# A change to a kernel

A Trainium2 kernel in raw Bass. Each change is traced through the code before it is run; then its result is given, and at the end why.

## The reference

~~~python
import numpy as np
import jax
import jax.numpy as jnp
def _softmax(x, axis=-1):
    return jax.nn.softmax(x, axis=axis)
def _gelu(x):
    return jax.nn.gelu(x, approximate=True)
def _silu(x):
    return jax.nn.silu(x)
def _sigmoid(x):
    return jax.nn.sigmoid(x)
def _layernorm(x, axis=-1, eps=1e-05):
    m = jnp.mean(x, axis=axis, keepdims=True)
    v = jnp.var(x, axis=axis, keepdims=True)
    return (x - m) / jnp.sqrt(v + eps)
def _scatter_add(tgt, idx, src, axis=0):
    return tgt.at[idx].add(src)
def _segment_sum(src, seg, n):
    return jax.ops.segment_sum(src, seg, n)
kernel_name = 'mk_seq_preln_d1_jaxref_r8_2949f0'
def setup_inputs(seed: int=0):
    np.random.seed(seed)
    _w = jnp.asarray
    def _L0_attn_setup():
        import jax, jax.numpy as jnp
        import numpy as np
        N_HEAD = 16
        key = jax.random.key(seed)
        k1, k2, k3 = jax.random.split(key, 3)
        B, T, C = (2, 256, 256)
        x = jax.random.normal(k1, (B, T, C), dtype=jnp.float32)
        w_attn = jax.random.normal(k2, (C, 3 * C), dtype=jnp.float32) * (1.0 / np.sqrt(C))
        w_proj = jax.random.normal(k3, (C, C), dtype=jnp.float32) * (1.0 / np.sqrt(C))
        return {'x': x, 'w_attn': w_attn, 'w_proj': w_proj}
    _L0_attn_in = _L0_attn_setup()
    def _L0_ffn_setup():
        import jax, jax.numpy as jnp
        import numpy as np
        B, S, D = (2, 256, 256)
        E, I, TOPK = (64, 96, 8)
        M = B * S
        CAP = 2 * (M * TOPK) // E
        def _moe(x, router_weight, gate_proj, up_proj, down_proj):
            b, s, d = x.shape
            xf = x.reshape(-1, d)
            m = xf.shape[0]
            logits = xf @ router_weight
            probs = jax.nn.softmax(logits.astype(jnp.float32), axis=-1)
            topw, topi = jax.lax.top_k(probs, TOPK)
            topw = topw / topw.sum(axis=-1, keepdims=True)
            flat_e = topi.reshape(-1)
            flat_w = topw.reshape(-1).astype(x.dtype)
            order = jnp.argsort(flat_e)
            se = flat_e[order]
            tok = order // TOPK
            counts = jax.ops.segment_sum(jnp.ones_like(flat_e), flat_e, num_segments=E)
            starts = jnp.cumsum(counts) - counts
            pos = jnp.arange(m * TOPK) - starts[se]
            valid = pos < CAP
            posc = jnp.minimum(pos, CAP - 1)
            xe = jnp.zeros((E, CAP, d), x.dtype).at[se, pos].set(xf[tok], mode='drop')
            h = jax.nn.silu(jnp.einsum('ecd,edi->eci', xe, gate_proj)) * jnp.einsum('ecd,edi->eci', xe, up_proj)
            ye = jnp.einsum('eci,eid->ecd', h, down_proj)
            contrib = jnp.where(valid[:, None], ye[se, posc], 0.0) * flat_w[order][:, None]
            out = jnp.zeros((m, d), x.dtype).at[tok].add(contrib)
            return out.reshape(b, s, d)
        key = jax.random.key(seed)
        k0, k1, k2, k3, k4 = jax.random.split(key, 5)
        return {'x': jax.random.normal(k0, (B, S, D), jnp.float32), 'router_weight': jax.random.normal(k1, (D, E), jnp.float32) * 0.02, 'gate_proj': jax.random.normal(k2, (E, D, I), jnp.float32) * 0.02, 'up_proj': jax.random.normal(k3, (E, D, I), jnp.float32) * 0.02, 'down_proj': jax.random.normal(k4, (E, I, D), jnp.float32) * 0.02}
    _L0_ffn_in = _L0_ffn_setup()
    _d = {'L0_attn_x': _L0_attn_in['x'], 'L0_attn_w_attn': _L0_attn_in['w_attn'], 'L0_attn_w_proj': _L0_attn_in['w_proj'], 'L0_ffn_router_weight': _L0_ffn_in['router_weight'], 'L0_ffn_gate_proj': _L0_ffn_in['gate_proj'], 'L0_ffn_up_proj': _L0_ffn_in['up_proj'], 'L0_ffn_down_proj': _L0_ffn_in['down_proj']}
    _x0 = _d['L0_attn_x']
    _d['L0_attn_x'] = jax.random.normal(jax.random.fold_in(jax.random.key(seed), 1), (8, 512, 256), dtype=_x0.dtype)
    del _x0
    return _d
def reference(L0_attn_x, L0_attn_w_attn, L0_attn_w_proj, L0_ffn_router_weight, L0_ffn_gate_proj, L0_ffn_up_proj, L0_ffn_down_proj):
    def _L0_attn_ref(x, w_attn, w_proj):
        import jax, jax.numpy as jnp
        import numpy as np
        N_HEAD = 16
        B, T, C = x.shape
        H = N_HEAD
        D = C // H
        qkv = x @ w_attn
        q, k, v = jnp.split(qkv, 3, axis=-1)
        q = q.reshape(B, T, H, D).transpose(0, 2, 1, 3)
        k = k.reshape(B, T, H, D).transpose(0, 2, 1, 3)
        v = v.reshape(B, T, H, D).transpose(0, 2, 1, 3)
        scale = 1.0 / np.sqrt(D).astype(np.float32)
        att = jnp.einsum('bhqd,bhkd->bhqk', q, k) * scale
        causal = jnp.tril(jnp.ones((T, T), dtype=bool))
        att = jnp.where(causal[None, None, :, :], att, jnp.float32(-jnp.inf))
        att = jax.nn.softmax(att, axis=-1)
        y = jnp.einsum('bhqk,bhkd->bhqd', att, v)
        y = y.transpose(0, 2, 1, 3).reshape(B, T, C)
        return y @ w_proj
    def _L0_ffn_ref(x, router_weight, gate_proj, up_proj, down_proj):
        import jax, jax.numpy as jnp
        import numpy as np
        B, S, D = (2, 256, 256)
        E, I, TOPK = (64, 96, 8)
        M = B * S
        CAP = 2 * (M * TOPK) // E
        def _moe(x, router_weight, gate_proj, up_proj, down_proj):
            b, s, d = x.shape
            xf = x.reshape(-1, d)
            m = xf.shape[0]
            logits = xf @ router_weight
            probs = jax.nn.softmax(logits.astype(jnp.float32), axis=-1)
            topw, topi = jax.lax.top_k(probs, TOPK)
            topw = topw / topw.sum(axis=-1, keepdims=True)
            flat_e = topi.reshape(-1)
            flat_w = topw.reshape(-1).astype(x.dtype)
            order = jnp.argsort(flat_e)
            se = flat_e[order]
            tok = order // TOPK
            counts = jax.ops.segment_sum(jnp.ones_like(flat_e), flat_e, num_segments=E)
            starts = jnp.cumsum(counts) - counts
            pos = jnp.arange(m * TOPK) - starts[se]
            valid = pos < CAP
            posc = jnp.minimum(pos, CAP - 1)
            xe = jnp.zeros((E, CAP, d), x.dtype).at[se, pos].set(xf[tok], mode='drop')
            h = jax.nn.silu(jnp.einsum('ecd,edi->eci', xe, gate_proj)) * jnp.einsum('ecd,edi->eci', xe, up_proj)
            ye = jnp.einsum('eci,eid->ecd', h, down_proj)
            contrib = jnp.where(valid[:, None], ye[se, posc], 0.0) * flat_w[order][:, None]
            out = jnp.zeros((m, d), x.dtype).at[tok].add(contrib)
            return out.reshape(b, s, d)
        return _moe(x, router_weight, gate_proj, up_proj, down_proj)
    x = L0_attn_x
    x = x + _L0_attn_ref(_layernorm(x, axis=-1), L0_attn_w_attn, L0_attn_w_proj)
    x = x + _L0_ffn_ref(_layernorm(x, axis=-1), L0_ffn_router_weight, L0_ffn_gate_proj, L0_ffn_up_proj, L0_ffn_down_proj)
    return x
_drawn_inputs = setup_inputs
def setup_inputs(seed=0):
    import zlib
    import numpy as np
    out = dict(_drawn_inputs(seed))
    spreads = {}
    factors = {'L0_ffn_router_weight': 8.0,
     'L0_ffn_gate_proj': 8.0,
     'L0_ffn_up_proj': 8.0,
     'L0_ffn_down_proj': 8.0}
    for name, (base, spread) in spreads.items():
        noise = np.random.default_rng([zlib.crc32(name.encode()), seed]).standard_normal(out[name].shape)
        drawn = base * np.exp(spread * noise) if base else spread * noise
        out[name] = jnp.asarray(drawn.astype(out[name].dtype))
    for name, factor in factors.items():
        out[name] = (out[name] * factor).astype(out[name].dtype)
    return out
~~~

## The kernel

This version passes the check below. Parts that the changes do not touch are left out, as marked.

~~~python
from contextlib import ExitStack
import concourse.bass as bass
from concourse import mybir
ALU = mybir.AluOpType
ACT = mybir.ActivationFunctionType
AX = mybir.AxisListType
F32 = mybir.dt.float32
BF16 = mybir.dt.bfloat16
I32 = mybir.dt.int32
U32 = mybir.dt.uint32
P = 128
B = 8
T = 512
C = 256
H = 16
D = 16
E = 64
I = 96
TOPK = 8
CAP = 128
N = B * T
TT = T // P
CC = C // P
GH = 4
NG = H // GH
ROWW = C + E
EPS = 1e-5
SCALE = 0.25
NEG = -1e30
QPART = (0, 0, 0, 1, 1, 2)
KPART = (0, 1, 2, 0, 1, 0)
KROWS = D * len(QPART)
MROWS = KROWS + 3
PAIRS = H // 2
LAG = PAIRS // 2
FILLS = (((0, 3, 0),), ((0, 2, 0), (0, 0, 384)), ((1, 3, 0),), ((1, 2, 0), (1, 0, 384)), ((0, 1, 0), (1, 1, 256)))
FP = len(FILLS)
NF = FP * PAIRS
MAXIMA = 4 * H
MBANKS = 3
ST_AT = {0: 0, 1: 512, 3: 896, 2: 1024}
PW = 1280
KB_OF_PART = ((0, 3), (1, 2))
def due(eng, sem, per, b, k, apart=None):
    if isinstance(b, int):
        if per * b + k > 0:
            eng.wait_ge(sem, per * b + k)
        return
    eng.wait_ge(sem, b * per + k)
    if apart is not None:
        eng.sem_inc(apart, 1)
def before(n):
    return n - MBANKS if n >= MBANKS else max(m for m in range(NF) if m % MBANKS == n) - NF
def maxima_by(n):
    pair, f = divmod(n, len(FILLS))
    return 8 * pair + sum(len(x) for x in FILLS[:f + 1])
def attention(nc, x, w_attn, w_proj, w_router, parts_d, acc0, acc1, table_d, maskT_d):
    x_v = x.rearrange("b (t p) c -> b p t c", p=P)
    acc0_v = acc0[0:N, :].rearrange("(b t p) c -> b p t c", t=TT, p=P)
    table_v = table_d.rearrange("(b t p) c -> b p t c", t=TT, p=P)
    with ExitStack() as ctx:
        def sb(name, shape, dt=F32):
            return ctx.enter_context(nc.sbuf_tensor(name, shape, dt))
        def sem(name):
            return ctx.enter_context(nc.semaphore(name))
# ... lines 66 to 81 left out
        rstd1 = sb("rstd1", [P, TT])
# ... lines 83 to 102 left out
        rstd2 = sb("rstd2", [P, TT])
        row = sb("row", [P, TT, ROWW])
# ... lines 105 to 112 left out
        wsum = sb("wsum", [P, TT])
        winv = sb("winv", [P, TT])
        chosenT = sb("chosenT", [P, T], BF16)
        ps_max = [ctx.enter_context(nc.psum_tensor(f"ps_max{n}", [P, T], F32)) for n in range(MBANKS)]
        ps_exp = [ctx.enter_context(nc.psum_tensor(f"ps_exp{n}", [P, T], F32)) for n in range(2)]
        ps_pv = ctx.enter_context(nc.psum_tensor("ps_pv", [P, T], F32))
        ps_jobs = [ctx.enter_context(nc.psum_tensor(f"ps_job{n}", [P, T], F32)) for n in range(2)]
        s_w = sem("weights_in")
        s_passed = sem("passed")
        s_zero = sem("zeros_ready")
        s_const = sem("consts_ready")
# ... lines 124 to 175 left out
        s_top = sem("topk_steps")
        s_ex = sem("router_exp_ready")
        s_rowst = sem("table_stored")
        s_ch_mm = sem("chosenT_in_psum")
        s_ch = sem("chosenT_ready")
        s_chst = sem("chosenT_stored")
        JOBS = [
            (0, 0, "yT", 0, -2), (0, 2, "yT", 1, -2), (0, 4, "npT", 3, -1),
            (1, 0, "proj", 0, -2), (1, 2, "proj", 1, -2), (1, 3, "xnT", 0, 1), (1, 4, "xnT", 1, 1),
# ... lines 185 to 191 left out
        ACT_AT = {
# ... lines 193 to 203 left out
            (7, 1): [("v", 1, 1)], (7, 4): [("ch", 0, -2)],
        }
        DVE_AT = {
            (0, 0): [("stat1", 0, 1), ("stat1", 1, 1)], (0, 1): [("stat1", 2, 1), ("stat1", 3, 1)],
            (0, 2): [("aggr1", 0, 1), ("neg0", 3, -1), ("neg1", 3, -1)],
            (0, 3): [("neg2", 3, -1), ("neg3", 3, -1)],
            (1, 0): [("shift1", 0, 1)], (1, 1): [("proj", 0, -2)], (1, 3): [("proj", 1, -2)],
            (2, 0): [("neg0", 0, 0), ("neg1", 0, 0)], (2, 1): [("neg2", 0, 0), ("neg3", 0, 0)],
            (2, 2): [("qk", 0, 1)], (2, 3): [("stat2", 0, -2), ("stat2", 1, -2)],
            (2, 4): [("stat2", 2, -2), ("stat2", 3, -2)],
            (3, 0): [("qk", 1, 1)], (3, 1): [("aggr2", 0, -2)], (3, 2): [("qk", 2, 1)], (3, 3): [("shift2", 0, -2)],
            (4, 0): [("qk", 3, 1), ("neg0", 1, 0)], (4, 1): [("neg1", 1, 0), ("neg2", 1, 0), ("neg3", 1, 0)],
            (5, 3): [("top8", 0, -2)], (5, 4): [("cut", 0, -2)],
            (6, 0): [("neg0", 2, 0), ("neg1", 2, 0)], (6, 1): [("neg2", 2, 0), ("neg3", 2, 0)],
            (6, 2): [("choose", 0, -2)], (6, 4): [("o", 0, -1)],
            (7, 0): [("o", 1, -1)], (7, 1): [("w0", 0, -2), ("w1", 0, -2)], (7, 2): [("o", 2, -1), ("w2", 0, -2)],
            (7, 3): [("o", 3, -1), ("w3", 0, -2)],
        }
        POOL_AT = {
            (0, 3): [("rstd1", 0, 1)], (3, 0): [("part3", 0, 1)], (3, 2): [("rstd2", 0, -2), ("part3", 1, 1)],
            (4, 0): [("part3", 2, 1)], (4, 2): [("part3", 3, 1)],
        }
        TAKEN = {"xnT": (s_xnT, 2), "qk": (s_rest, 4), "v": (s_v, 2), "npT": (s_npT, 4), "o": (s_y, 4),
                 "yT": (s_yT, 2), "proj": (s_x2, 2), "x2T": (s_x2T, 2), "lg": (s_lg, 1), "ch": (s_ch, 1)}
        BANK = {(name, k): n % 2 for n, (_, _, name, k, _) in enumerate(JOBS)}
        def there(rep, off):
            return 0 <= rep + off < B
        def expo(i, rep, p):
            if p < LAG:
                return (i - 1, (rep - 1) % 2, 2 * (p + LAG)) if there(rep, -1) else None
            return (i, rep % 2, 2 * (p - LAG)) if there(rep, 0) else None
        def walk(eng, body):
            for i in range(-1, 3):
                body(i, i)
            with eng.Fori(3, B - 2, 2) as i:
                body(i, 3)
                body(i + 1, 4)
            for i in range(B - 1, B + 2):
                body(i, i)
        block = ctx.enter_context(nc.Block())
        @block.sync
        def _(sp):
            def body(i, rep):
                on = lambda off: 0 <= rep + off < B
                def negmax_rows(b, par, g):
                    due(sp, s_npT, NG, b, g + 1)
                    for n in range(3):
                        sp.dma_start(Qs[par][KROWS + n:KROWS + n + 1, GH * g:GH * g + GH, :],
                                     npT[GH * n:GH * n + GH, :]).then_inc(s_nrow[g], 16)
                if on(1):
                    due(sp, s_xn, TT, i, TT)
                    sp.dma_start(xa[:, :, :], x_v[i + 1]).then_inc(s_xa, 16)
                if on(-1):
                    negmax_rows(i - 1, (rep - 1) % 2, 3)
                if on(-2):
                    due(sp, s_x2, 2, i - 3, 2)
                    sp.dma_start(xb[:, :, :], x_v[i - 2]).then_inc(s_xb, 16)
                if on(-2):
                    due(sp, s_x2, 2, i - 2, 2)
                    sp.dma_start(acc0_v[i - 2], x2[:, :, :]).then_inc(s_x2st, 16)
                if on(0):
                    negmax_rows(i, rep % 2, 0)
                if on(1):
                    due(sp, s_p3, 4, i + 1, 4)
                    for n in range(3):
                        sp.dma_start(parts_d[i + 1, n].rearrange("(g p) t -> p g t", p=P),
                                     part[n][:, :, :]).then_inc(s_pst, 16)
                if on(0):
                    negmax_rows(i, rep % 2, 1)
                if on(1):
                    due(sp, s_pst, 48, i + 1, 48, apart=s_passed)
                    par = (rep + 1) % 2
                    for half in range(2):
                        if on(-1) and half == 0:
                            due(sp, s_sT, NF, i - 1, NF)
                        if on(0) and half == 1:
                            due(sp, s_s, NF, i, NF // 2 + 1)
                        h0 = half * H // 2
                        for st, off, which in ((Ks, C, KPART), (Qs, 0, QPART)):
                            for n, m in enumerate(which):
                                src = parts_d[i + 1, m, off:off + C, :].rearrange("(h d) t -> d h t", d=D)
                                sp.dma_start(st[par][D * n:D * n + D, h0:h0 + H // 2, :],
                                             src[:, h0:h0 + H // 2, :]).then_inc(s_stk[half], 16)
                if on(0):
                    negmax_rows(i, rep % 2, 2)
                if isinstance(i, int) and i == 0:
                    sp.wait_ge(s_zero, 1)
                    sp.dma_start(acc0[N:N + P, :], zeros[:, :]).then_inc(s_acc, 16)
                    sp.dma_start(acc1.rearrange("(t p) c -> p t c", p=P),
                                 zeros[:, :].unsqueeze(1).to_broadcast([P, N // P + 1, C])).then_inc(s_acc, 16)
                if on(-2):
                    due(sp, s_top, 15, i - 2, 15)
                    sp.dma_start(table_v[i - 2], row[:, :, :]).then_inc(s_rowst, 16)
                    due(sp, s_ch, 1, i - 2, 1)
                    sp.dma_start(maskT_d[i - 2], chosenT[:, :]).then_inc(s_chst, 16)
            walk(sp, body)
            sp.wait_ge(s_acc, 32)
            sp.wait_ge(s_x2st, 16 * B)
            sp.wait_ge(s_rowst, 16 * B)
            sp.wait_ge(s_chst, 16 * B)
        @block.gpsimd
        def _(pool):
            pool.memset(zeros[:, :], 0.0).then_inc(s_zero, 1)
            for m in (ident, identb, causal):
                pool.memset(m[:, :], 0.0).then_inc(s_id0, 1)
            pool.memset(minus_half[:, :], -0.5).then_inc(s_const, 1)
            pool.wait_ge(s_id0, 3)
            for m in (ident, identb):
                pool.affine_select(out=m[:, :], in_=m[:, :], compare_op=ALU.not_equal, fill=1.0, base=0,
                                   pattern=[[-1, P]], channel_multiplier=1).then_inc(s_const, 1)
            diag = causal[:, T - P:T]
            pool.affine_select(out=diag, in_=diag, compare_op=ALU.is_ge, fill=NEG, base=0,
                               pattern=[[-1, P]], channel_multiplier=1).then_inc(s_const, 1)
            for v in Va:
                pool.memset(v[:, :, :, D:2 * D], 1.0).then_inc(s_vones, 1)
            pool.wait_ge(s_const, 4)
            def rstd(s_mv, s_ve, s_rs, mv, ve, out, b):
                due(pool, s_mv, TT, b, TT, apart=s_passed)
                pool.tensor_scalar(ve[:, :], mv[:, :, 1], EPS, None, ALU.add).then_inc(s_ve, 1)
                due(pool, s_ve, 1, b, 1)
                pool.tensor_tensor(out[:, :], ve[:, :], minus_half[:, 0:TT], ALU.pow).then_inc(s_rs, 1)
            def body(i, rep):
                for p in range(PAIRS):
                    for f in range(FP):
                        if (e := expo(i, rep, p)) is not None:
                            b, _, h0 = e
                            n = FP * (h0 // 2) + f
                            if f == FP - 1:
                                at = h0 % (2 * GH)
                                diag, blocks = pT[:, at:at + 2, ST_AT[2]:ST_AT[2] + P], 2
                            else:
                                v = pT[:, (h0 + f // 2) % (2 * GH), :].rearrange("p (a n) -> p a n", n=P)
                                diag, blocks = (v[:, 0:1, :], 1) if f % 2 == 0 else (v[:, 4:8:3, :], 2)
                            due(pool, s_exp, NF, b, n + 1, apart=s_passed)
                            pool.affine_select(out=diag, in_=diag, compare_op=ALU.is_ge, fill=0.0, base=0,
                                               pattern=[[0, blocks], [1, P]], channel_multiplier=-1)\
                                .then_inc(s_msk, 1)
                        for name, k, off in POOL_AT.get((p, f), ()):
                            if not there(rep, off):
                                continue
                            b = i + off
                            if name == "rstd1":
                                due(pool, s_xn, TT, b, 0)
                                rstd(s_mv1, s_ve1, s_rs1, mv1, ve1, rstd1, b)
                            if name == "rstd2":
                                due(pool, s_row, TT, b, 0)
                                rstd(s_mv2, s_ve2, s_rs2, mv2, ve2, rstd2, b)
                            if name == "part3":
                                due(pool, s_pst, 48, b, 0)
                                due(pool, s_p2, 4, b, k + 1)
                                pool.tensor_tensor(part[2][:, k, :], rest[:, k % 2, :], part[1][:, k, :],
                                                   ALU.subtract).then_inc(s_p3, 1)
            walk(pool, body)
        @block.scalar
        def _(act):
# ... lines 359 to 366 left out
            def take(name, k, b, par):
# ... lines 368 to 419 left out
                    due(act, s_x2T_mm, 2, b, k + 1)
                    act.activation(xn2T[:, k, :], ps_job[:, :], ACT.Copy).then_inc(s_x2T, 1)
                if name == "ch":
                    due(act, s_chst, 16, b, 0)
                    due(act, s_ch_mm, 1, b, 1)
                    act.activation(chosenT[:, :], job_b[:, 0:T], ACT.Copy).then_inc(s_ch, 1)
            def body(i, rep):
                for p in range(PAIRS):
                    for f in range(FP):
                        if (e := expo(i, rep, p)) is not None:
                            b, _, h0 = e
                            n = FP * (h0 // 2) + f
                            if f == 0:
                                due(act, s_pv, NG, b, h0 // GH - 1)
                            due(act, s_sT, NF, b, n + 1)
                            at = (h0 + f // 2) % (2 * GH)
                            if f == FP - 1:
                                at = h0 % (2 * GH)
                                dst = pT[:, at:at + 2, ST_AT[2]:PW]
                                src = ps_exp[n % 2][:, :].rearrange("p (h n) -> p h n", h=2)
                            else:
                                c = T * (f % 2)
                                dst, src = pT[:, at, c:c + T], ps_exp[n % 2][:, :]
                            act.activation(dst, src, ACT.Exp, scale=SCALE).then_inc(s_exp, 1)
                        for name, k, off in ACT_AT.get((p, f), ()):
                            if there(rep, off):
                                take(name, k, i + off, (rep + off) % 2)
            walk(act, body)
        @block.tensor
        def _(pe):
            pe.wait_ge(s_const, 4)
            pe.wait_ge(s_w, 48)
            pe.wait_ge(s_ones, 2)
            pe.wait_ge(s_vones, 2)
# ... lines 454 to 514 left out
            def body(i, rep):
                last = {BANK[j[2], j[3]]: (j, i - 1) for j in JOBS if there(rep - 1, j[4])}
                for p in range(PAIRS):
                    for f in range(FP):
                        if there(rep, 0):
                            if f == 0 and p % (PAIRS // 2) == 0:
                                due(pe, s_stk[p // (PAIRS // 2)], 192, i, 192)
                            max_fill(i, rep % 2, p, f)
                        if (e := expo(i, rep, p)) is not None:
                            exp_fill(*e, f)
                        for j in JOBS:
                            _, _, name, k, off = j
                            if j[0:2] != (p, f) or not there(rep, off):
                                continue
                            bank = BANK[name, k]
                            if bank in last:
                                (_, _, lname, lk, loff), li = last[bank]
                                taken, per = TAKEN[lname]
                                due(pe, taken, per, li + loff, lk + 1)
                            job(name, k, i + off)
                            last[bank] = (j, i)
                        if f in (1, 3):
                            off = 0 if p >= 6 else -1
                            if there(rep, off):
                                g = (p + 2) // 2 % NG
                                value_part(i + off, (rep + off) % 2, g, p % 2, f // 2)
# ... lines 541 to 576 left out
        def _(dve):
            for k in Ks:
                dve.memset(k[KROWS:P, :, :], 1.0).then_inc(s_ones, 1)
            dve.wait_ge(s_const, 4)
            def negmax(b, g, step):
                m = rowmax[:, :, GH * g:GH * g + GH]
                if step == 0:
                    due(dve, s_np_mm, NG, b, g)
                    due(dve, s_max, MAXIMA, b, 4 * GH * (g + 1))
                    dve.tensor_scalar(nparts[:, :, 0, :], m, -1.0, None, ALU.mult).then_inc(s_np, 1)
                    return
                due(dve, s_np, 4 * NG, b, 4 * g + step)
                if step == 1:
                    dve.scalar_tensor_tensor(out=nrest[:, :, :], in0=m, scalar=-1.0, in1=nparts[:, :, 0, :],
                                             op0=ALU.mult, op1=ALU.subtract).then_inc(s_np, 1)
                if step == 2:
                    dve.tensor_copy(nparts[:, :, 1, :], nrest[:, :, :]).then_inc(s_np, 1)
                if step == 3:
                    dve.tensor_tensor(nparts[:, :, 2, :], nrest[:, :, :], nparts[:, :, 1, :],
                                      ALU.subtract).then_inc(s_np, 1)
# ... lines 597 to 615 left out
            def take(name, k, b):
# ... lines 617 to 658 left out
                if name == "w1":
                    due(dve, s_top, 15, b, 12)
                    dve.tensor_reduce(wsum[:, :], wts[:, :, :], AX.X, ALU.add).then_inc(s_top, 1)
                if name == "w2":
                    due(dve, s_top, 15, b, 13)
                    dve.reciprocal(winv[:, :], wsum[:, :]).then_inc(s_top, 1)
                if name == "w3":
                    due(dve, s_rowst, 16, b, 0)
                    due(dve, s_top, 15, b, 14)
                    dve.tensor_tensor(row[:, :, C:ROWW], wts[:, :, :],
                                      winv[:, :].unsqueeze(2).to_broadcast([P, TT, E]), ALU.mult).then_inc(s_top, 1)
            def body(i, rep):
                for p in range(PAIRS):
                    for f in range(FP):
                        if there(rep, 0):
                            n = FP * p + f
                            due(dve, s_s, NF, i, n + 1, apart=s_passed)
                            for head, qb, at in FILLS[f]:
                                h, w, o = 2 * p + head, P * (qb + 1), T * (n % MBANKS) + at
                                dve.tensor_tensor_reduce(junk[:, o:o + w], ps_max[n % MBANKS][:, at:at + w],
                                                         causal[:, T - w:T], 1.0, 0.0, ALU.add, ALU.max,
                                                         rowmax[:, qb, h:h + 1]).then_inc(s_max, 1)
                        for name, k, off in DVE_AT.get((p, f), ()):
                            if not there(rep, off):
                                continue
                            if name[:3] == "neg":
                                negmax(i + off, k, int(name[3]))
                            elif name[:-1] in ("stat", "aggr", "shift"):
                                norm_step(name, k, i + off)
                            else:
                                take(name, k, i + off)
            walk(dve, body)
def experts(nc, gate, up, down, acc, table_d, maskT_d, out):
    GRP = 4
    RING = 2 * GRP
    LEAD = 6
    with ExitStack() as ctx:
        def sb(name, shape, dt=F32):
            return ctx.enter_context(nc.sbuf_tensor(name, shape, dt))
        def sem(name):
            return ctx.enter_context(nc.semaphore(name))
        HALF = CAP // 2
        picked = sb("picked", [P, N], BF16)
        count = sb("count", [P, N + CAP])
        ranks = sb("ranks", [P, HALF])
        found = sb("found", [P, HALF], U32)
        spread = sb("spread", [P, CAP])
        pick = sb("pick", [P, E])
        ident = sb("ident2", [P, P])
# ... lines 708 to 724 left out
        ps_idx = ctx.enter_context(nc.psum_tensor("ps_idx", [P, 512], F32))
        ps_x = [ctx.enter_context(nc.psum_tensor(f"ps_x{n}", [P, 512], F32)) for n in range(2)]
        ps_h = [ctx.enter_context(nc.psum_tensor(f"ps_h{n}", [P, 512], F32)) for n in range(2)]
        ps_y = [ctx.enter_context(nc.psum_tensor(f"ps_y{n}", [P, 512], F32)) for n in range(2)]
        s_pk = sem("picked_in")
        s_passed = sem("passed2")
        s_cst = sem("consts2_ready")
        s_cf = sem("const2_fill")
        s_cnt = sem("count_ready")
        s_fnd = sem("found_ready")
        s_spr = sem("spread_ready")
        s_idx_mm = sem("idx_in_psum")
        s_idx = sem("idx_ready")
# ... lines 738 to 759 left out
        out_v = out.rearrange("b (t p) c -> b p t c", p=P)
        @block.sync
        def _(sp):
            sp.dma_start(picked[:, :].rearrange("p (b t) -> p b t", b=B),
                         maskT_d.rearrange("b p t -> p b t")).then_inc(s_pk, 16)
            def load(q, n):
                sp.dma_start(wg[:, n, :, :], gate_v[q]).then_inc(s_w[n], 16)
                sp.dma_start(wu[:, n, :, :], up_v[q]).then_inc(s_w[n], 16)
                sp.dma_start(wd[:, n, :, :], down_v[q]).then_inc(s_w[n], 16)
            load(0, 0)
            load(1, 1)
            with sp.Fori(1, E // RING) as r:
                for n in range(2):
                    sp.wait_ge(s_y_mm, r * RING + (GRP * (n + 1) - RING))
                    load(r * 2 + n, n)
            sp.wait_ge(s_sc[0], 16 * E // 2)
            sp.wait_ge(s_sc[1], 16 * E // 2)
            for b in range(B):
                if b >= 2:
                    sp.wait_ge(s_res, b - 1)
                sp.dma_start(ga[:, b % 2, :, :], acc_v[0][b]).then_inc(s_in[b % 2], 16)
                sp.dma_start(gb[:, b % 2, :, :], acc_v[1][b]).then_inc(s_in[b % 2], 16)
            for n in range(2):
                sp.wait_ge(s_out[n], 16 * B // 2)
        @block.gpsimd
        def _(pool):
            pool.memset(ident[:, :], 0.0).then_inc(s_cf, 1)
            pool.memset(pick[:, :], 0.0).then_inc(s_cf, 1)
            pool.memset(spread[:, :], 0.0).then_inc(s_cf, 1)
            pool.iota(count[:, N:N + CAP], pattern=[[1, CAP]], base=1, channel_multiplier=0,
                      allow_small_or_imprecise_dtypes=True).then_inc(s_cst, 1)
            for n in range(2):
                pool.wait_ge(s_cst, n + 1)
                pool.iota(ranks[HALF * n:HALF * n + HALF, :], pattern=[[1, HALF]], base=1 + HALF * n,
                          channel_multiplier=0, allow_small_or_imprecise_dtypes=True).then_inc(s_cst, 1)
            pool.wait_ge(s_cf, 3)
            pool.wait_ge(s_cst, 3)
            pool.affine_select(out=ident[:, :], in_=ident[:, :], compare_op=ALU.not_equal, fill=1.0, base=0,
                               pattern=[[-1, P]], channel_multiplier=1).then_inc(s_cst, 1)
            for n in range(2):
                pool.wait_ge(s_cst, n + 4)
                half = pick[HALF * n:HALF * n + HALF, :]
                pool.affine_select(out=half, in_=half, compare_op=ALU.not_equal, fill=1.0, base=0,
                                   pattern=[[-1, E]], channel_multiplier=1).then_inc(s_cst, 1)
            def gather(e, k):
                pool.wait_ge(s_gi, e + 1)
                pool.sem_inc(s_passed, 1)
                pool.indirect_dma_start(out=xe[:, k, :], out_offset=None, in_=table_d,
                                        in_offset=bass.IndirectOffsetOnAxis(ap=gidx[:, k:k + 1], axis=0))\
                    .then_inc(s_xe[k], 16)
            def add(e, k):
                n = k % 2
                pool.wait_ge(s_ys, e + 1)
                if not (isinstance(e, int) and e < 2):
                    pool.wait_ge(s_sc[n], e * 8 - 8 * n)
                pool.sem_inc(s_passed, 1)
                pool.indirect_dma_start(out=acc[n], out_offset=bass.IndirectOffsetOnAxis(ap=sidx[:, k:k + 1], axis=0),
                                        in_=ys[:, k % 4, :], in_offset=None, bounds_check=N + CAP - 1,
                                        oob_is_err=True, compute_op=ALU.add).then_inc(s_sc[n], 16)
            for k in range(LEAD):
                gather(k, k)
            for k in range(RING):
                gather(k + LEAD, (k + LEAD) % RING)
                add(k, k)
            with pool.Fori(RING, E - 2 * RING + 1, RING) as e:
                for k in range(RING):
                    gather(e + (k + LEAD), (k + LEAD) % RING)
                    add(e + k, k)
            for k in range(RING):
                if k + LEAD < RING:
                    gather(E - RING + k + LEAD, k + LEAD)
                add(E - RING + k, k)
            pool.wait_ge(s_sc[0], 16 * E // 2)
            pool.wait_ge(s_sc[1], 16 * E // 2)
        @block.vector
        def _(dve):
            dve.wait_ge(s_pk, 16)
            dve.wait_ge(s_cst, 6)
            dve.tensor_tensor_scan(count[:, 0:N], picked[:, :], picked[:, :], 0.0, ALU.add, ALU.max)\
               .then_inc(s_cnt, 1)
            dve.wait_ge(s_cnt, 1)
            for n in range(HALF // 8):
                dve.max_index(found[:, 8 * n:8 * n + 8], ranks[:, 8 * n:8 * n + 8], count[:, :]).then_inc(s_fnd, 1)
            dve.wait_ge(s_fnd, HALF // 8)
            for n in range(2):
                dve.tensor_copy(spread[HALF * n:HALF * n + HALF, HALF * n:HALF * n + HALF],
                                found[HALF * n:HALF * n + HALF, :]).then_inc(s_spr, 1)
            dve.wait_ge(s_idx_mm, 1)
            dve.tensor_scalar(src_idx[:, :], ps_idx[:, 0:E], float(N - 1), None, ALU.min).then_inc(s_idx, 1)
            dve.tensor_copy(dst_idx[:, :], ps_idx[:, 0:E]).then_inc(s_idx, 1)
            dve.wait_ge(s_idx, 2)
# ... lines 851 to 890 left out
        def _(act):
            def step(e, n):
                act.wait_ge(s_xT_mm, e + 1)
                if not (isinstance(e, int) and e < 2):
                    act.wait_ge(s_h_mm, e - 1)
                act.activation(xeT[:, n, :, :].rearrange("p a t -> p (a t)"), ps_x[n][:, 0:2 * CAP],
                               ACT.Copy).then_inc(s_xT, 1)
            def squash(e, n):
                act.wait_ge(s_h_mm, e + 1)
                if not (isinstance(e, int) and e < 2):
                    act.wait_ge(s_ga, e - 1)
                act.activation(th[:, n, :], ps_h[n][0:I, 0:CAP], ACT.Tanh, scale=0.5).then_inc(s_th, 1)
            step(0, 0)
            for e in range(2):
                step(e + 1, (e + 1) % 2)
                squash(e, e)
            with act.Fori(2, E - 2, 2) as e:
                for n in range(2):
                    step(e + (n + 1), (n + 1) % 2)
                    squash(e + n, n)
            step(E - 1, 1)
            squash(E - 2, 0)
            squash(E - 1, 1)
            for b in range(B):
                act.wait_ge(s_res, b + 1)
                act.dma_start(out_v[b], res[:, b % 2, :, :]).then_inc(s_out[b % 2], 16)
        @block.tensor
        def _(pe):
            pe.wait_ge(s_cst, 6)
            pe.wait_ge(s_spr, 2)
            pe.matmul(ps_idx[:, 0:E], spread[:, :], pick[:, :], start=True, stop=True).then_inc(s_idx_mm, 1)
            def turn(e, k, waited):
                n = k % 2
# ... lines 924 to 968 left out
def layer_kernel(nc, x, w_attn, w_proj, w_router, gate, up, down, out):
    parts_d = nc.dram_tensor("parts_d", [B, 3, 2 * C, T], BF16, kind="Internal").ap()
    acc = [nc.dram_tensor(f"acc{n}_d", [N + CAP, C], F32, kind="Internal").ap() for n in range(2)]
    table_d = nc.dram_tensor("table_d", [N, ROWW], F32, kind="Internal").ap()
    maskT_d = nc.dram_tensor("maskT_d", [B, P, T], BF16, kind="Internal").ap()
    attention(nc, x, w_attn, w_proj, w_router, parts_d, acc[0], acc[1], table_d, maskT_d)
    experts(nc, gate, up, down, acc, table_d, maskT_d, out)
_INS = ["L0_attn_x", "L0_attn_w_attn", "L0_attn_w_proj", "L0_ffn_router_weight", "L0_ffn_gate_proj",
        "L0_ffn_up_proj", "L0_ffn_down_proj"]
_OUTS = [((B, T, C), "float32")]
def kernel(**inputs):
# ... lines 980 to 985 left out
    for name in _INS:
        a = _np.ascontiguousarray(inputs[name])
        arrays[f"in_{name}_dram"] = a
        args.append(nc.dram_tensor(f"in_{name}_dram", a.shape, _mybir.dt.from_np(a.dtype), kind="ExternalInput").ap())
    for i, (shape, dtype) in enumerate(_OUTS):
        dt = _mybir.dt.from_np(_np.dtype(dtype))
        args.append(nc.dram_tensor(f"out_{i}_dram", shape, dt, kind="ExternalOutput").ap())
# ... lines 993 to 997 left out
~~~

## The check

Each version is built for the chip and then run in the instruction-level simulator with its race detector on. The run must end, and the outputs must be finite and agree with the reference within bounds. A version can fail by a data race, a semaphore race, a deadlock, NaN or inf, wrong values, a read of memory that it has not written, or a refusal by the build. The simulator fills memory that was never written with NaN and refuses most reads of bytes that still belong to an earlier tile.

## Change 1, to the kernel above

~~~diff
--- before.py
+++ after.py
@@ -39,6 +39,10 @@
 MAXIMA = 4 * H
 MBANKS = 3
 ST_AT = {0: 0, 1: 512, 3: 896, 2: 1024}
+HALF = CAP // 2
+FINDS = HALF // 8
+RANK_STEPS = 5 + FINDS
+RANK_0 = 2
 PW = 1280
 KB_OF_PART = ((0, 3), (1, 2))
 def due(eng, sem, per, b, k, apart=None):
@@ -54,7 +58,7 @@
 def maxima_by(n):
     pair, f = divmod(n, len(FILLS))
     return 8 * pair + sum(len(x) for x in FILLS[:f + 1])
-def attention(nc, x, w_attn, w_proj, w_router, parts_d, acc0, acc1, table_d, maskT_d):
+def attention(nc, x, w_attn, w_proj, w_router, parts_d, acc0, acc1, table_d, first):
     x_v = x.rearrange("b (t p) c -> b p t c", p=P)
     acc0_v = acc0[0:N, :].rearrange("(b t p) c -> b p t c", t=TT, p=P)
     table_v = table_d.rearrange("(b t p) c -> b p t c", t=TT, p=P)
@@ -113,6 +117,12 @@
         wsum = sb("wsum", [P, TT])
         winv = sb("winv", [P, TT])
         chosenT = sb("chosenT", [P, T], BF16)
+        chosen_before = sb("chosen_before", [P, 1])
+        count = sb("count", [P, T + HALF])
+        far = sb("far", [P, 1])
+        found = sb("found", [P, HALF], U32)
+        moved = sb("moved", [P, HALF])
+        ranks = count[:, T:T + HALF]
         ps_max = [ctx.enter_context(nc.psum_tensor(f"ps_max{n}", [P, T], F32)) for n in range(MBANKS)]
         ps_exp = [ctx.enter_context(nc.psum_tensor(f"ps_exp{n}", [P, T], F32)) for n in range(2)]
         ps_pv = ctx.enter_context(nc.psum_tensor("ps_pv", [P, T], F32))
@@ -178,7 +188,7 @@
         s_rowst = sem("table_stored")
         s_ch_mm = sem("chosenT_in_psum")
         s_ch = sem("chosenT_ready")
-        s_chst = sem("chosenT_stored")
+        s_rk = sem("rank_steps")
         JOBS = [
             (0, 0, "yT", 0, -2), (0, 2, "yT", 1, -2), (0, 4, "npT", 3, -1),
             (1, 0, "proj", 0, -2), (1, 2, "proj", 1, -2), (1, 3, "xnT", 0, 1), (1, 4, "xnT", 1, 1),
@@ -204,15 +214,18 @@
             (7, 1): [("v", 1, 1)], (7, 4): [("ch", 0, -2)],
         }
         DVE_AT = {
-            (0, 0): [("stat1", 0, 1), ("stat1", 1, 1)], (0, 1): [("stat1", 2, 1), ("stat1", 3, 1)],
-            (0, 2): [("aggr1", 0, 1), ("neg0", 3, -1), ("neg1", 3, -1)],
-            (0, 3): [("neg2", 3, -1), ("neg3", 3, -1)],
+            (0, 0): [("neg0", 3, -1), ("neg1", 3, -1)], (0, 1): [("neg2", 3, -1), ("neg3", 3, -1), ("stat1", 0, 1)],
+            (0, 2): [("stat1", 1, 1), ("stat1", 2, 1)],
+            (0, 3): [("stat1", 3, 1), ("aggr1", 0, 1)],
             (1, 0): [("shift1", 0, 1)], (1, 1): [("proj", 0, -2)], (1, 3): [("proj", 1, -2)],
             (2, 0): [("neg0", 0, 0), ("neg1", 0, 0)], (2, 1): [("neg2", 0, 0), ("neg3", 0, 0)],
             (2, 2): [("qk", 0, 1)], (2, 3): [("stat2", 0, -2), ("stat2", 1, -2)],
             (2, 4): [("stat2", 2, -2), ("stat2", 3, -2)],
             (3, 0): [("qk", 1, 1)], (3, 1): [("aggr2", 0, -2)], (3, 2): [("qk", 2, 1)], (3, 3): [("shift2", 0, -2)],
             (4, 0): [("qk", 3, 1), ("neg0", 1, 0)], (4, 1): [("neg1", 1, 0), ("neg2", 1, 0), ("neg3", 1, 0)],
+            (3, 4): [("count", 0, -3)], (4, 2): [("find", 0, -3)], (4, 3): [("find", 1, -3)],
+            (4, 4): [("find", 2, -3)], (5, 0): [("find", 3, -3)], (5, 1): [("find", 4, -3)],
+            (5, 2): [("find", 5, -3)], (6, 3): [("find", 6, -3)], (7, 4): [("find", 7, -3), ("keep", 0, -3)],
             (5, 3): [("top8", 0, -2)], (5, 4): [("cut", 0, -2)],
             (6, 0): [("neg0", 2, 0), ("neg1", 2, 0)], (6, 1): [("neg2", 2, 0), ("neg3", 2, 0)],
             (6, 2): [("choose", 0, -2)], (6, 4): [("o", 0, -1)],
@@ -220,7 +233,7 @@
             (7, 3): [("o", 3, -1), ("w3", 0, -2)],
         }
         POOL_AT = {
-            (0, 3): [("rstd1", 0, 1)], (3, 0): [("part3", 0, 1)], (3, 2): [("rstd2", 0, -2), ("part3", 1, 1)],
+            (0, 4): [("rstd1", 0, 1)], (3, 0): [("part3", 0, 1)], (3, 2): [("rstd2", 0, -2), ("part3", 1, 1)],
             (4, 0): [("part3", 2, 1)], (4, 2): [("part3", 3, 1)],
         }
         TAKEN = {"xnT": (s_xnT, 2), "qk": (s_rest, 4), "v": (s_v, 2), "npT": (s_npT, 4), "o": (s_y, 4),
@@ -238,7 +251,7 @@
             with eng.Fori(3, B - 2, 2) as i:
                 body(i, 3)
                 body(i + 1, 4)
-            for i in range(B - 1, B + 2):
+            for i in range(B - 1, B + 3):
                 body(i, i)
         block = ctx.enter_context(nc.Block())
         @block.sync
@@ -258,6 +271,9 @@
                 if on(-2):
                     due(sp, s_x2, 2, i - 3, 2)
                     sp.dma_start(xb[:, :, :], x_v[i - 2]).then_inc(s_xb, 16)
+                if on(-3):
+                    due(sp, s_top, 15, i - 3, 15)
+                    sp.dma_start(table_v[i - 3], row[:, :, :]).then_inc(s_rowst, 16)
                 if on(-2):
                     due(sp, s_x2, 2, i - 2, 2)
                     sp.dma_start(acc0_v[i - 2], x2[:, :, :]).then_inc(s_x2st, 16)
@@ -291,19 +307,21 @@
                     sp.dma_start(acc0[N:N + P, :], zeros[:, :]).then_inc(s_acc, 16)
                     sp.dma_start(acc1.rearrange("(t p) c -> p t c", p=P),
                                  zeros[:, :].unsqueeze(1).to_broadcast([P, N // P + 1, C])).then_inc(s_acc, 16)
-                if on(-2):
-                    due(sp, s_top, 15, i - 2, 15)
-                    sp.dma_start(table_v[i - 2], row[:, :, :]).then_inc(s_rowst, 16)
-                    due(sp, s_ch, 1, i - 2, 1)
-                    sp.dma_start(maskT_d[i - 2], chosenT[:, :]).then_inc(s_chst, 16)
             walk(sp, body)
             sp.wait_ge(s_acc, 32)
             sp.wait_ge(s_x2st, 16 * B)
             sp.wait_ge(s_rowst, 16 * B)
-            sp.wait_ge(s_chst, 16 * B)
         @block.gpsimd
         def _(pool):
             pool.memset(zeros[:, :], 0.0).then_inc(s_zero, 1)
+            pool.iota(far[:, :], pattern=[[0, 1]], base=N - T, channel_multiplier=0,
+                      allow_small_or_imprecise_dtypes=True).then_inc(s_const, 1)
+            pool.iota(ranks, pattern=[[1, HALF]], base=1, channel_multiplier=0,
+                      allow_small_or_imprecise_dtypes=True).then_inc(s_const, 1)
+            pool.wait_ge(s_const, 2)
+            for half in (far[HALF:P, :], ranks[HALF:P, :]):
+                pool.tensor_scalar(half, half, float(HALF), None, ALU.add).then_inc(s_const, 1)
+            pool.wait_ge(s_const, 4)
             for m in (ident, identb, causal):
                 pool.memset(m[:, :], 0.0).then_inc(s_id0, 1)
             pool.memset(minus_half[:, :], -0.5).then_inc(s_const, 1)
@@ -316,7 +334,7 @@
                                pattern=[[-1, P]], channel_multiplier=1).then_inc(s_const, 1)
             for v in Va:
                 pool.memset(v[:, :, :, D:2 * D], 1.0).then_inc(s_vones, 1)
-            pool.wait_ge(s_const, 4)
+            pool.wait_ge(s_const, 8)
             def rstd(s_mv, s_ve, s_rs, mv, ve, out, b):
                 due(pool, s_mv, TT, b, TT, apart=s_passed)
                 pool.tensor_scalar(ve[:, :], mv[:, :, 1], EPS, None, ALU.add).then_inc(s_ve, 1)
@@ -420,7 +438,7 @@
                     due(act, s_x2T_mm, 2, b, k + 1)
                     act.activation(xn2T[:, k, :], ps_job[:, :], ACT.Copy).then_inc(s_x2T, 1)
                 if name == "ch":
-                    due(act, s_chst, 16, b, 0)
+                    due(act, s_rk, RANK_STEPS, b - 1, RANK_0 + 1)
                     due(act, s_ch_mm, 1, b, 1)
                     act.activation(chosenT[:, :], job_b[:, 0:T], ACT.Copy).then_inc(s_ch, 1)
             def body(i, rep):
@@ -447,7 +465,7 @@
             walk(act, body)
         @block.tensor
         def _(pe):
-            pe.wait_ge(s_const, 4)
+            pe.wait_ge(s_const, 8)
             pe.wait_ge(s_w, 48)
             pe.wait_ge(s_ones, 2)
             pe.wait_ge(s_vones, 2)
@@ -577,7 +595,9 @@
         def _(dve):
             for k in Ks:
                 dve.memset(k[KROWS:P, :, :], 1.0).then_inc(s_ones, 1)
-            dve.wait_ge(s_const, 4)
+            dve.memset(chosen_before[:, :], 0.0).then_inc(s_rk, 1)
+            dve.memset(first[:, :], 4.0 * N).then_inc(s_rk, 1)
+            dve.wait_ge(s_const, 8)
             def negmax(b, g, step):
                 m = rowmax[:, :, GH * g:GH * g + GH]
                 if step == 0:
@@ -667,6 +687,26 @@
                     due(dve, s_top, 15, b, 14)
                     dve.tensor_tensor(row[:, :, C:ROWW], wts[:, :, :],
                                       winv[:, :].unsqueeze(2).to_broadcast([P, TT, E]), ALU.mult).then_inc(s_top, 1)
+            def rank(name, k, b):
+                if name == "count":
+                    due(dve, s_rk, RANK_STEPS, b, RANK_0)
+                    due(dve, s_ch, 1, b, 1, apart=s_passed)
+                    dve.tensor_tensor_scan(count[:, 0:T], chosenT[:, :], chosenT[:, :], chosen_before[:, 0:1],
+                                           ALU.add, ALU.max).then_inc(s_rk, 1)
+                if name == "find":
+                    if k == 0:
+                        due(dve, s_rk, RANK_STEPS, b, RANK_0 + 1, apart=s_passed)
+                    dve.max_index(found[:, 8 * k:8 * k + 8], ranks[:, 8 * k:8 * k + 8], count[:, :]).then_inc(s_rk, 1)
+                if name == "keep":
+                    due(dve, s_rk, RANK_STEPS, b, RANK_0 + 1 + FINDS)
+                    dve.tensor_copy(chosen_before[:, :], count[:, T - 1:T]).then_inc(s_rk, 1)
+                    dve.tensor_scalar(moved[:, :], found[:, :], float(T), far[:, 0:1], ALU.is_ge, ALU.mult)\
+                       .then_inc(s_rk, 1)
+                    due(dve, s_rk, RANK_STEPS, b, RANK_0 + 3 + FINDS)
+                    dve.tensor_tensor(moved[:, :], moved[:, :], found[:, :], ALU.add).then_inc(s_rk, 1)
+                    due(dve, s_rk, RANK_STEPS, b, RANK_0 + 4 + FINDS)
+                    dve.scalar_tensor_tensor(out=first[:, :], in0=first[:, :], scalar=-float(T), in1=moved[:, :],
+                                             op0=ALU.add, op1=ALU.min).then_inc(s_rk, 1)
             def body(i, rep):
                 for p in range(PAIRS):
                     for f in range(FP):
@@ -685,10 +725,12 @@
                                 negmax(i + off, k, int(name[3]))
                             elif name[:-1] in ("stat", "aggr", "shift"):
                                 norm_step(name, k, i + off)
+                            elif name in ("count", "find", "keep"):
+                                rank(name, k, i + off)
                             else:
                                 take(name, k, i + off)
             walk(dve, body)
-def experts(nc, gate, up, down, acc, table_d, maskT_d, out):
+def experts(nc, gate, up, down, acc, table_d, first, out):
     GRP = 4
     RING = 2 * GRP
     LEAD = 6
@@ -697,11 +739,6 @@
             return ctx.enter_context(nc.sbuf_tensor(name, shape, dt))
         def sem(name):
             return ctx.enter_context(nc.semaphore(name))
-        HALF = CAP // 2
-        picked = sb("picked", [P, N], BF16)
-        count = sb("count", [P, N + CAP])
-        ranks = sb("ranks", [P, HALF])
-        found = sb("found", [P, HALF], U32)
         spread = sb("spread", [P, CAP])
         pick = sb("pick", [P, E])
         ident = sb("ident2", [P, P])
@@ -726,12 +763,9 @@
         ps_x = [ctx.enter_context(nc.psum_tensor(f"ps_x{n}", [P, 512], F32)) for n in range(2)]
         ps_h = [ctx.enter_context(nc.psum_tensor(f"ps_h{n}", [P, 512], F32)) for n in range(2)]
         ps_y = [ctx.enter_context(nc.psum_tensor(f"ps_y{n}", [P, 512], F32)) for n in range(2)]
-        s_pk = sem("picked_in")
         s_passed = sem("passed2")
         s_cst = sem("consts2_ready")
         s_cf = sem("const2_fill")
-        s_cnt = sem("count_ready")
-        s_fnd = sem("found_ready")
         s_spr = sem("spread_ready")
         s_idx_mm = sem("idx_in_psum")
         s_idx = sem("idx_ready")
@@ -760,8 +794,6 @@
         out_v = out.rearrange("b (t p) c -> b p t c", p=P)
         @block.sync
         def _(sp):
-            sp.dma_start(picked[:, :].rearrange("p (b t) -> p b t", b=B),
-                         maskT_d.rearrange("b p t -> p b t")).then_inc(s_pk, 16)
             def load(q, n):
                 sp.dma_start(wg[:, n, :, :], gate_v[q]).then_inc(s_w[n], 16)
                 sp.dma_start(wu[:, n, :, :], up_v[q]).then_inc(s_w[n], 16)
@@ -786,18 +818,11 @@
             pool.memset(ident[:, :], 0.0).then_inc(s_cf, 1)
             pool.memset(pick[:, :], 0.0).then_inc(s_cf, 1)
             pool.memset(spread[:, :], 0.0).then_inc(s_cf, 1)
-            pool.iota(count[:, N:N + CAP], pattern=[[1, CAP]], base=1, channel_multiplier=0,
-                      allow_small_or_imprecise_dtypes=True).then_inc(s_cst, 1)
-            for n in range(2):
-                pool.wait_ge(s_cst, n + 1)
-                pool.iota(ranks[HALF * n:HALF * n + HALF, :], pattern=[[1, HALF]], base=1 + HALF * n,
-                          channel_multiplier=0, allow_small_or_imprecise_dtypes=True).then_inc(s_cst, 1)
             pool.wait_ge(s_cf, 3)
-            pool.wait_ge(s_cst, 3)
             pool.affine_select(out=ident[:, :], in_=ident[:, :], compare_op=ALU.not_equal, fill=1.0, base=0,
                                pattern=[[-1, P]], channel_multiplier=1).then_inc(s_cst, 1)
             for n in range(2):
-                pool.wait_ge(s_cst, n + 4)
+                pool.wait_ge(s_cst, n + 1)
                 half = pick[HALF * n:HALF * n + HALF, :]
                 pool.affine_select(out=half, in_=half, compare_op=ALU.not_equal, fill=1.0, base=0,
                                    pattern=[[-1, E]], channel_multiplier=1).then_inc(s_cst, 1)
@@ -833,17 +858,10 @@
             pool.wait_ge(s_sc[1], 16 * E // 2)
         @block.vector
         def _(dve):
-            dve.wait_ge(s_pk, 16)
-            dve.wait_ge(s_cst, 6)
-            dve.tensor_tensor_scan(count[:, 0:N], picked[:, :], picked[:, :], 0.0, ALU.add, ALU.max)\
-               .then_inc(s_cnt, 1)
-            dve.wait_ge(s_cnt, 1)
-            for n in range(HALF // 8):
-                dve.max_index(found[:, 8 * n:8 * n + 8], ranks[:, 8 * n:8 * n + 8], count[:, :]).then_inc(s_fnd, 1)
-            dve.wait_ge(s_fnd, HALF // 8)
+            dve.wait_ge(s_cst, 3)
             for n in range(2):
-                dve.tensor_copy(spread[HALF * n:HALF * n + HALF, HALF * n:HALF * n + HALF],
-                                found[HALF * n:HALF * n + HALF, :]).then_inc(s_spr, 1)
+                dve.tensor_scalar(spread[HALF * n:HALF * n + HALF, HALF * n:HALF * n + HALF],
+                                  first[HALF * n:HALF * n + HALF, :], float(N - T), None, ALU.add).then_inc(s_spr, 1)
             dve.wait_ge(s_idx_mm, 1)
             dve.tensor_scalar(src_idx[:, :], ps_idx[:, 0:E], float(N - 1), None, ALU.min).then_inc(s_idx, 1)
             dve.tensor_copy(dst_idx[:, :], ps_idx[:, 0:E]).then_inc(s_idx, 1)
@@ -916,7 +934,7 @@
                 act.dma_start(out_v[b], res[:, b % 2, :, :]).then_inc(s_out[b % 2], 16)
         @block.tensor
         def _(pe):
-            pe.wait_ge(s_cst, 6)
+            pe.wait_ge(s_cst, 3)
             pe.wait_ge(s_spr, 2)
             pe.matmul(ps_idx[:, 0:E], spread[:, :], pick[:, :], start=True, stop=True).then_inc(s_idx_mm, 1)
             def turn(e, k, waited):
@@ -970,9 +988,9 @@
     parts_d = nc.dram_tensor("parts_d", [B, 3, 2 * C, T], BF16, kind="Internal").ap()
     acc = [nc.dram_tensor(f"acc{n}_d", [N + CAP, C], F32, kind="Internal").ap() for n in range(2)]
     table_d = nc.dram_tensor("table_d", [N, ROWW], F32, kind="Internal").ap()
-    maskT_d = nc.dram_tensor("maskT_d", [B, P, T], BF16, kind="Internal").ap()
-    attention(nc, x, w_attn, w_proj, w_router, parts_d, acc[0], acc[1], table_d, maskT_d)
-    experts(nc, gate, up, down, acc, table_d, maskT_d, out)
+    with nc.sbuf_tensor("first_token", [P, HALF], F32) as first:
+        attention(nc, x, w_attn, w_proj, w_router, parts_d, acc[0], acc[1], table_d, first)
+        experts(nc, gate, up, down, acc, table_d, first, out)
 _INS = ["L0_attn_x", "L0_attn_w_attn", "L0_attn_w_proj", "L0_ffn_router_weight", "L0_ffn_gate_proj",
         "L0_ffn_up_proj", "L0_ffn_down_proj"]
 _OUTS = [((B, T, C), "float32")]
~~~

### Trace

1. Hunks in order.
 - Constants: `HALF`=64, `FINDS`=8, `RANK_STEPS`=13, `RANK_0`=2.
 - `attention` takes SBUF tensor `first`; it gains `chosen_before`, `count` [P,576], `far`, `found`, `moved`, and `ranks` as a view of `count`.
 - `s_chst` gives way to `s_rk`.
 - `DVE_AT`: group-3 negmax moves earlier, stat1/aggr1 later; count/find/keep are added at offset -3. `rstd1` moves to (0,4) on Pool.
 - `walk` ends at B+2=10.
 - Sync: the `row` store moves to offset -3; mask stores go.
 - Pool builds `far` and `ranks`; `s_const` total 4 becomes 8.
 - ACT `ch` waits on `s_rk`; PE and DVE wait for 8.
 - DVE adds two memsets, `rank` and its dispatch.
 - `experts` drops `picked`, `count`, `found` and their semaphores; `s_cst` total 6 becomes 3; `spread` comes from `first`.
 - `layer_kernel` drops `maskT_d` and holds `first` over both phases.

2. Constants on `s_const`. Two iotas give 2; `wait_ge(s_const, 2)`; two `tensor_scalar` on partitions 64..127 give 4; `wait_ge(s_const, 4)`. Then `minus_half`, two identities and `diag` give 8. Printed consumers (Pool, PE, DVE) wait for 8. The half updates read what iota wrote, after a completion wait, so the Trainium skill's GPSIMD warning that consecutive Pool instructions are no barrier between cores is met. All operands are SBUF. Lines 359 to 366 of ACT are left out, so a wait there cannot be judged.

3. Trip ranges. The `Fori` gives i=3,5, with bodies 3,4,5,6; then 7,8,9,10. Offset -3 is live for rep 3..10, giving b=0..7 once each, symbolic for 0..3. At i=10 nothing else is live: `there(10,-2)` is 8, outside. Final `s_rowst` is 8*16=128, which is what the closing wait asks. No `DVE_AT` key appears twice, so no entry is overwritten.

4. `s_rk` by hand. The two memsets give 2. For b=0: count waits 2, makes 3; eight finds make 4..11; find 0 waits 3. `keep` waits 11; copy makes 12, mask 13; wait 13; add makes 14; wait 14; min makes 15. For b=1 count waits 13+2=15. For b=7 count waits 93 and the last value is 106. Every increment comes from DVE, and each of these DVE waits names the total of everything issued before it, so no other increment can meet it. Same-engine read-after-write matters, since the Trainium skill's VectorE page says the DRAIN does not make it safe: scan to find, find to mask, mask to add, add to min, copy to the next scan are each separated by such a wait. The copy and the mask are mutually independent.

5. Is `chosenT` overwritten early, with its DMA gone? ACT `ch` for b runs at (7,4) of body b+2 and waits `13*(b-1)+3`. For b=0 that is -10 and `due` skips it; for b=1 (i=3, symbolic) it is 3, the completed count(0); for b=7 it is 81=13*6+3, count(6). The reader waits `due(dve, s_ch, 1, b, 1, ...)`. Could this cycle? count(b-1) sits at (3,4) of body b+2, ahead of (7,4), and needs `ch` of the body before. The `due` lines order both directions without a loop.

6. The arithmetic. Partition p<64 has ranks 1..64, p>=64 has 65..128. The scan starts from `chosen_before`, so `count[:,0:512]` is a global running count. Can a rank be found again in a later block? Yes: with 5 carried and token 0 unchosen, rank 5 matches at 0. Then `first-512` competes with 0; the real earlier value f<512 has become f-512<0, and min keeps it. Closed by `op0=ALU.add, op1=ALU.min`.

7. Ranks not found. The match lands at 512+j in the copy of the ranks. Adding `far` 3584 (3648 in the upper half) gives 4096+rank-1. After block 0, first=min(15872, 4096+rank-1). Each block takes off 512, so before block 7's min the candidate is 512+rank-1, still above any true find (at most 511). Experts add N-T=3584: unfound becomes 4096+rank-1, as the removed table gave; found in block b becomes f-512*(7-b)+3584=f+512b. All values are small integers, exact in fp32.

8. Operands. The scan takes a [P,1] fp32 initial, read after its wait. `tensor_scalar` mixes an immediate and an fp32 pointer; the Trainium skill requires a common dtype only for two pointers. `found` is U32 and converts on read. All DVE SBUF inputs of the two-input forms begin at partition 0, and the `spread` halves at 64n on both sides, so no quadrant mismatch. First writers: `found` by eight finds covering columns 0..63, `first` and `chosen_before` by memset, `count` tail by Pool.
 Neighbours: `top8` and `cut` fall between whole finds; no find pair is split by printed code.

9. The moved `row` store. `w3` for b=i-3 is at (7,3) of body i-1. In body i Sync first passes group-3 rows, whose npT job is at PE (0,4), then stores. `w3` of i-2 waits `due(dve, s_rowst, 16, b, 0)`, satisfied by a store that needs nothing late in body i. Its feature half is written in ACT's `norm`, left out; whether it waits is not shown, but the store was an asynchronous read there before as well, and its new place needs no work of body i after slot (1,0). No cycle is visible.

10. Shifted normalisation. DVE finishes `aggr1` at (0,3), Pool `rstd1` at (0,4) after its exp mask, DVE `shift1` at (1,0). Pool needs ACT exp (0,4), which needs PE (0,4), whose printed bank spacing `MBANKS` reaches back to DVE (0,1). None needs DVE (1,0). Moving negmax 3 earlier asks for all 64 maxima of i-1 and for its npT 2 job, all issued in the previous body. The shift opens no loop in printed lines.

11. Experts. Pool's `wait_ge(s_cf, 3)` precedes the `ident` select; then `s_cst` goes 1, 2, 3 with waits 1 and 2 between. DVE's wait for 3 therefore also covers the `spread` memset. PE waits 3 and `s_spr` 2.

12. End of the attention phase. Sync's removed `s_chst` wait has no `s_rk` counterpart: keep(7) raises `s_rk` to 106 and nobody waits for it. DVE then reads `first`, and experts' tensors may reuse `moved` or `found`. Is this ordered? Only the exit of `nc.Block()` stands between. The Trainium skill does not say what it emits. A block boundary that joins the engines with a drain orders it; one that only joins sequencers would leave a race. In the earlier code the closing Sync waits reached the last DVE result, so that code does not settle it. A phase boundary that frees and reuses SBUF and semaphores makes an engine join likely, but this is the open point.

13. Space: attention grows by 2304+3*256+8=3080 bytes per partition; the total cannot be formed from the printed declarations.

14. Weighing. Counts, trips, rank algebra and operand rules all close. The riskiest new access is the experts' read of `first` after the last min, ordered by the block boundary alone; a possible data race there ranks first among faults, space second. The in-loop hazard on `chosenT` is closed by `due(act, s_rk, RANK_STEPS, b - 1, RANK_0 + 1)`. The forecast is a pass.

Verdict before the run: it passes the check (chance of passing: 77 in 100).

### Result

The version passed the check.

## Why change 1 passed

A near version gave wrong values:

~~~text
output 0 (8, 512, 256): relative error 1.231e+00 (under 2e-2 is asked for); farthest at (1, 488, 142): -0.0719432607293129 for 35.777984619140625
~~~

From that version to this one (the hunks that bear on the fault; 2 others are left out):

~~~diff
--- before.py
+++ after.py
@@ -594,4 +596,6 @@
             for k in Ks:
                 dve.memset(k[KROWS:P, :, :], 1.0).then_inc(s_ones, 1)
+            dve.memset(chosen_before[:, :], 0.0).then_inc(s_rk, 1)
+            dve.memset(first[:, :], 4.0 * N).then_inc(s_rk, 1)
             dve.wait_ge(s_const, 8)
             def negmax(b, g, step):
@@ -684,12 +688,7 @@
                     dve.tensor_tensor(row[:, :, C:ROWW], wts[:, :, :],
                                       winv[:, :].unsqueeze(2).to_broadcast([P, TT, E]), ALU.mult).then_inc(s_top, 1)
-            def rank(name, k, b, first_batch):
+            def rank(name, k, b):
                 if name == "count":
-                    if not first_batch:
-                        due(dve, s_rk, RANK_STEPS, b, 0)
-                        dve.tensor_copy(chosen_before[:, :], count[:, T - 1:T]).then_inc(s_rk, 1)
-                    else:
-                        dve.memset(chosen_before[:, :], 0.0).then_inc(s_rk, 1)
-                    due(dve, s_rk, RANK_STEPS, b, 1)
+                    due(dve, s_rk, RANK_STEPS, b, RANK_0)
                     due(dve, s_ch, 1, b, 1, apart=s_passed)
                     dve.tensor_tensor_scan(count[:, 0:T], chosenT[:, :], chosenT[:, :], chosen_before[:, 0:1],
@@ -697,18 +696,16 @@
                 if name == "find":
                     if k == 0:
-                        due(dve, s_rk, RANK_STEPS, b, 2, apart=s_passed)
+                        due(dve, s_rk, RANK_STEPS, b, RANK_0 + 1, apart=s_passed)
                     dve.max_index(found[:, 8 * k:8 * k + 8], ranks[:, 8 * k:8 * k + 8], count[:, :]).then_inc(s_rk, 1)
                 if name == "keep":
-                    due(dve, s_rk, RANK_STEPS, b, 2 + HALF // 8)
+                    due(dve, s_rk, RANK_STEPS, b, RANK_0 + 1 + FINDS)
+                    dve.tensor_copy(chosen_before[:, :], count[:, T - 1:T]).then_inc(s_rk, 1)
                     dve.tensor_scalar(moved[:, :], found[:, :], float(T), far[:, 0:1], ALU.is_ge, ALU.mult)\
                        .then_inc(s_rk, 1)
-                    due(dve, s_rk, RANK_STEPS, b, 3 + HALF // 8)
-                    if first_batch:
-                        dve.tensor_tensor(first[:, :], moved[:, :], found[:, :], ALU.add).then_inc(s_rk, 2)
-                    else:
-                        dve.tensor_tensor(moved[:, :], moved[:, :], found[:, :], ALU.add).then_inc(s_rk, 1)
-                        due(dve, s_rk, RANK_STEPS, b, 4 + HALF // 8)
-                        dve.scalar_tensor_tensor(out=first[:, :], in0=first[:, :], scalar=-float(T), in1=moved[:, :],
-                                                 op0=ALU.add, op1=ALU.min).then_inc(s_rk, 1)
+                    due(dve, s_rk, RANK_STEPS, b, RANK_0 + 3 + FINDS)
+                    dve.tensor_tensor(moved[:, :], moved[:, :], found[:, :], ALU.add).then_inc(s_rk, 1)
+                    due(dve, s_rk, RANK_STEPS, b, RANK_0 + 4 + FINDS)
+                    dve.scalar_tensor_tensor(out=first[:, :], in0=first[:, :], scalar=-float(T), in1=moved[:, :],
+                                             op0=ALU.add, op1=ALU.min).then_inc(s_rk, 1)
             def body(i, rep):
                 for p in range(PAIRS):
@@ -730,5 +727,5 @@
                                 norm_step(name, k, i + off)
                             elif name in ("count", "find", "keep"):
-                                rank(name, k, i + off, rep + off == 0)
+                                rank(name, k, i + off)
                             else:
                                 take(name, k, i + off)
~~~

The easiest place to break was the start of the running count. `walk` emits `body(i, 3)` once inside `eng.Fori(3, B - 2, 2)`, so that body runs for i=3 and i=5. At offset -3 these are batches 0 and 2.

The near version chose its seed with `rep + off == 0`, which holds for rep 3 on both trips. At batch 2 it again ran `dve.memset(chosen_before[:, :], 0.0)`, restarting the ranks at 1, and its `first_batch` branch overwrote `first` without `ALU.min`. The positions from batches 0 and 1 were lost. With either branch a batch raised `s_rk` by 13 in all, so nothing hung. The message fits: the farthest element is in batch 1, with -0.0719 for 35.778, as when a token's expert part is missing. That this element lost its part for this reason is likely; the message does not name it.

The passing version has no such test. `dve.memset(chosen_before[:, :], 0.0)` and `dve.memset(first[:, :], 4.0 * N)` run once, before `walk`. Every batch then does the same scan, copy and min. The seed 16384 becomes 15872 at batch 0, above any candidate there (at most 4223). The deciding rule comes from the code: a Python test on `rep` holds for every trip of the loop body.

The trace in hindsight. Steps 4, 6 and 7 decided it: the uniform 13 steps per batch, the carried count and the seeded min give the right token in every batch. Step 3 listed the symbolic trips but did not remark that rep 3 serves batches 0 and 2, which is why seeding outside `walk` matters. Recounted: `s_rk` ends at 2+8*13=106, ACT's last wait is 81, growth is 3080 bytes. Steps 9 and 10 rested partly on left-out lines (`norm_step`, the fills, the takes), and step 12 on a guess about the block boundary. The pass settles, for the simulator, the doubt of step 12 and the space of step 13; on a chip, not run.

To carry over. When a first-iteration case is selected by a Python value inside a hardware loop body, list every trip that shares that value. A seed set once before the loop, with one uniform update, avoids the alias.
